# A change to a kernel

A Trainium2 kernel in Tile. Each change is traced through the code before it is run; then its result is given, and at the end why.

## The kernel

This version passes the check below. Parts that the changes do not touch are left out, as marked.

~~~python
from contextlib import ExitStack
import concourse.bass as bass
import concourse.tile as tile
from concourse import mybir
from concourse.masks import make_identity
from concourse._compat import with_exitstack
F32 = mybir.dt.float32
F32R = mybir.dt.float32r
BF16 = mybir.dt.bfloat16
I32 = mybir.dt.int32
AF = mybir.ActivationFunctionType
OP = mybir.AluOpType
AX = mybir.AxisListType
ENG = mybir.EngineType
PSUM = bass.MemoryType.PSUM
DRAM = bass.MemoryType.DRAM
P = 128
T = 4
Q = 19
# ... lines 20 to 24 left out
def bcast_rows(ap, n):
    return bass.AP(tensor=ap.tensor, offset=ap.offset, ap=[[0, P], [1, n]])
@with_exitstack
def tile_gps_layer(ctx: ExitStack, tc: tile.TileContext, a, out):
    nc = tc.nc
    x, src, dst = a["x"], a["src"], a["dst"]
    N, D = x.shape
    E = src.shape[0]
    F = a["W0_0"].shape[1]
    NE, _, FE = a["W1e"].shape
    DC, FC, EC = D // P, F // P, FE // P
    H = 8
    DK = D // H
    NB = -(-(N + 1) // P)
    NGRP = -(-NB // T)
    J = NB + 1
    W = D + 1
    GW = (0, W)
    def rows_of(b):
        return min(P, N - b * P)
    def blocks(g):
        return range(g * T, min(NB, g * T + T))
    def load_rows(tiles, bs, queue):
        whole = [b for b in bs if rows_of(b) == P]
        if whole:
            queue.dma_start(
                tiles[:, :len(whole)],
                x[whole[0] * P:(whole[-1] + 1) * P, :].rearrange("(t p) d -> p t d", p=P))
        for i, b in enumerate(bs):
            if (r := rows_of(b)) < P:
                nc.vector.memset(tiles[:, i], 0.0)
                if r > 0:
                    queue.dma_start(tiles[:r, i], x[b * P:b * P + r, :])
    const = ctx.enter_context(tc.tile_pool(name="const", bufs=1))
# ... lines 59 to 65 stand in the diff
    make_identity(nc, ident)
    ones = const.tile([P, P], F32, name="ones")
    nc.vector.memset(ones, 1.0)
    onesb = const.tile([P, P], BF16, name="onesb")
    nc.vector.memset(onesb, 1.0)
    eps = const.tile([P, 1], F32, name="eps")
    nc.vector.memset(eps, EPS)
    jmp = const.tile([P, P], I32, name="jmp")
    nc.gpsimd.iota(jmp, pattern=[[1, P]], base=0, channel_multiplier=-1)
    after = const.tile([P, P], BF16, name="after")
# ... lines 76 to 96 stand in the diff
        pl_ = p1.enter_context(tc.tile_pool(name="pl", bufs=2, space=PSUM))
        pt1 = p1.enter_context(tc.tile_pool(name="pt1", bufs=2, space=PSUM))
        pgm = p1.enter_context(tc.tile_pool(name="pgm", bufs=1, space=PSUM))
        NP = -(-NB // 2)
        full = max(d for d in range(1, P + 1) if E % d == 0)
        PER = E // full
        CS = PER // STEP
        with ExitStack() as samples:
            sp = samples.enter_context(tc.tile_pool(name="samples", bufs=1))
            dsts = sp.tile([P, PER], I32, name="dsts")
            nc.sync.dma_start(dsts[:full], dst.rearrange("(p k) -> p k", k=PER))
            smf = sp.tile([P, CS], F32, name="smf")
            nc.vector.tensor_copy(smf[:full], dsts[:full].rearrange("p (c s) -> p c s", s=STEP)[:, :, 0])
            edge_i = sp.tile([P, NB], I32, name="edge_i")
# ... lines 111 to 114 left out
            nc.vector.tensor_tensor(less[:full], smf[:full, None, :].to_broadcast([full, NB, CS]),
                                    edge[:full, :, None].to_broadcast([full, NB, CS]), op=OP.is_lt)
            cnt = sp.tile([P, NB], F32, name="cnt")
            nc.vector.tensor_reduce(cnt[:full], less[:full], AX.X, OP.add)
            pb = pt1.tile([P, 512], F32, name="tp")
            nc.tensor.matmul(pb[:1, :NB], ones[:full, :1], cnt[:full], start=True, stop=True)
            begin_f = sp.tile([1, NB], F32, name="begin_f")
            nc.vector.tensor_scalar(begin_f, pb[:1, :NB], -1.0, float(STEP), op0=OP.add, op1=OP.mult)
            begin = w1.tile([1, NB], I32, name="begin")
            nc.vector.tensor_scalar(begin, begin_f, 0.0, float(E - Q * P), op0=OP.max, op1=OP.min)
            row_i = sp.tile([P, NP, Q, 2], I32, name="row_i")
# ... lines 126 to 131 stand in the diff
            nc.vector.tensor_add(bsum, bsum, rowb[:, 2])
        wk = p1.enter_context(tc.tile_pool(name="work1", bufs=2))
        sm = p1.enter_context(tc.tile_pool(name="small", bufs=2))
        jdx_i = w1.tile([P, J, 2], I32, name="jdx_i")
        nc.gpsimd.iota(jdx_i, pattern=[[1, J], [0, 2]], base=64, channel_multiplier=0)
        jdx = w1.tile([P, J, 2], BF16, name="jdx")
        nc.vector.tensor_copy(jdx, jdx_i)
        mark = w1.tile([P, P], BF16, name="mark")
        nc.vector.tensor_scalar(mark, jmp, 0.0, float(BIG), op0=OP.is_equal, op1=OP.mult)
# ... lines 141 to 151 left out
        XB = 2
        xns = [w1.tile([P, T, W], F32, name=f"xn{k}") for k in range(XB)]
        for xn in xns:
            nc.vector.memset(xn[:, :, D:], 1.0)
        fits = w1.tile([P, NP, Q, 2], BF16, name="fits")
# ... lines 157 to 159 left out
        nc.tensor.matmul(gram[:, :2 * W - P], zeros[:, :P], zeros[:, :2 * W - P], start=True, stop=False)
        eds = w1.tile([P, NP, 2, 2, Q], I32, name="eds")
        if NB % 2:
            nc.vector.memset(eds[:, NP - 1, :, 1], 0)
        p1.enter_context(tc.manual_schedule(engines={ENG.PE, ENG.DVE, ENG.Activation, ENG.SP}))
        def load_nodes(g):
            load_rows(xns[g % XB][:, :, :D], blocks(g), nc.sync)
        def nodes(g):
            bs = blocks(g)
            n = len(bs)
            xn = xns[g % XB]
# ... lines 171 to 181 left out
            nc.scalar.activation(sd[:, :n], mv[:, :n, 1], AF.Sqrt, bias=eps)
# ... lines 183 to 185 left out
            nc.vector.scalar_tensor_tensor(off[:, :n], mv[:, :n, 0], -1.0, rs[:, :n], op0=OP.mult,
                                           op1=OP.mult)
            yield
            for i in range(n):
                nc.scalar.activation(xn[:, i, :D], xn[:, i, :D], AF.Identity, bias=off[:, i:i + 1],
                                     scale=rs[:, i:i + 1])
            part = sent[:, bs[0]:bs[-1] + 1]
            nc.scalar.copy(part[:, :, 0], xn[:, :n, :D])
            yield
            yield
            xnT = wk.tile([P, DC, T * P], F32, name="xnT", bufs=1)
            for c in range(DC):
                tp = pt1.tile([P, T * P], F32, name="tp")
                for i in range(n):
                    nc.tensor.transpose(tp[:, i * P:(i + 1) * P], xn[:, i, c * P:(c + 1) * P], ident)
                nc.scalar.copy(xnT[:, c, :n * P], tp[:, :n * P])
                yield
            nc.scalar.dma_start(xnT_d[:, :, bs[0] * P:(bs[-1] + 1) * P], xnT[:, :, :n * P])
            nc.vector.tensor_sub(part[:, :, 1], xn[:, :n, :D], part[:, :, 0].bitcast(F32))
            yield
            for i, b in enumerate(bs):
                for c in range(DC):
                    nc.tensor.matmul(gram[:, GW[c]:GW[c] + W - c * P], xn[:, i, c * P:(c + 1) * P],
                                     xn[:, i, c * P:], start=False,
                                     stop=(b == NB - 1 and c == DC - 1))
                yield
            if g + XB < NGRP:
# ... lines 213 to 226 stand in the diff
        def pairs(b, size):
            return slice(b * size, min(NP, b * size + size))
        def edges(k):
            s = pairs(k, PK)
            n = s.stop - s.start
            ed = eds[:, s].rearrange("p a k r q -> p (a k r q)")
            tmp = sm.tile([P, PK, 2, 2, Q], I32, name="tmp", bufs=1)
            blk = sm.tile([P, PK, 2, Q, 2], BF16, name="blk", bufs=1)
            loc = sm.tile([P, PK, 2, Q, 2], BF16, name="loc", bufs=1)
# ... lines 236 to 244 left out
            def tile_(name, dt=BF16, **kw):
                return flat(sm.tile([P, PK, Q, 2], dt, name=name, **kw)[:, :n])
# ... lines 247 to 257 left out
            nc.vector.scalar_tensor_tensor(half, ld, float(P // 2), own, op0=OP.is_ge, op1=OP.mult)
# ... lines 259 to 261 left out
            nc.vector.scalar_tensor_tensor(half, half, float(NB), bs_, op0=OP.mult, op1=OP.max)
            nc.vector.tensor_mul(swap, swap, up)
            yield
            key = sm.tile([P, PK, Q, 2], BF16, name="key")
            nc.vector.scalar_tensor_tensor(flat(key[:, :n]), half, 64.0, mask, op0=OP.add,
                                           op1=OP.mult)
            yield
            pay = sm.tile([P, PK, 2, Q, 2], BF16, name="pay")
            nc.vector.scalar_tensor_tensor(flat(pay[:, :n, 0]), ld, 1.0, swap, op0=OP.add, op1=OP.add)
            yield
            nc.vector.scalar_tensor_tensor(flat(pay[:, :n, 1]), ls, 1.0, swap, op0=OP.add,
# ... lines 273 to 275 left out
            nc.vector.tensor_scalar(base, up, float(CAP), float(1 - BIG), op0=OP.mult, op1=OP.add)
            facts[k] = key, pay, mask, own, base
        def of_batch(b):
            k, i = divmod(b, PK // PB)
            n = min(PB, NP - b * PB)
            key, pay, *rest = facts[k]
            s = slice(i * PB, i * PB + n)
            return n, key[:, s], pay[:, s], *(t[:, s] for t in rest)
        QS = [(q, min(Q, q + 4)) for q in range(0, Q, 4)]
        def rank_of(b, m):
            hot, sofar = hots[b]
            i, (q0, q1) = m // len(QS), QS[m % len(QS)]
            pp = pr.tile([P, 4, J * 2], F32, name="rk")
            h = hot[:, i].rearrange("p q j r -> p q (j r)")
            nc.tensor.matmul(pp[:, :q1 - q0], mark, h[:, q0:q1], start=True, stop=False)
            for q, d in ((2, 2),) if q0 == 0 else ((q0, 4),) if q1 - q0 == 4 else ((q0, 2), (q0 + 2, 1)):
                s, e = q // 2 - 1, max(1, d // 2)
                nc.tensor.matmul(
                    pp[:, q - q0:q - q0 + d].rearrange("p (s e) j -> p s e j", s=e), onesb,
                    sofar[:, i, s:s + e, None, :].to_broadcast([P, e, d // e, J * 2]),
# ... lines 296 to 299 left out
        def count(b):
# ... lines 301 to 311 left out
            nc.vector.tensor_add(sofar[:, :n], h[:, :n, 0:Q - 1:2], h[:, :n, 1:Q:2])
            yield
            for q in range(1, Q // 2):
# ... lines 315 to 318 left out
        def assign(b):
            n, key, pay, mask, own, base = of_batch(b)
            hot, _ = hots[b]
            rank = sm.tile([P, PB, Q, 2], F32, name="rank")
            for m in range(n * len(QS)):
                i, (q0, q1) = m // len(QS), QS[m % len(QS)]
                nc.vector.tensor_reduce(rank[:, i, q0:q1], ranks.pop((b, m)), AX.X, OP.max)
# ... lines 326 to 331 left out
            room = sm.tile([P, PB, Q, 2], F32, name="room")
            rm = flat(room[:, :n])
            fit = fits[:, pairs(b, PB)]
            nc.vector.scalar_tensor_tensor(rm, own, -float(P - CAP), rk, op0=OP.mult, op1=OP.add)
            yield
            nc.vector.scalar_tensor_tensor(flat(fit), rm, float(BIG + CAP), mask, op0=OP.is_lt,
                                           op1=OP.mult)
            nc.vector.tensor_add(rk, rk, base)
            yield
            slot = sm.tile([P, PB, Q, 2], BF16, name="slot")
            nc.vector.tensor_mul(flat(slot[:, :n]), rk, flat(fit))
            yield
            for i in range(n):
                routes = []
                for q0, q1 in QS:
# ... lines 347 to 349 left out
                    nc.vector.tensor_tensor(
                        route[:, :nq], iota2[:, None].to_broadcast([P, nq, P, 2]),
                        slot[:, i, q0:q1, None, :].to_broadcast([P, nq, P, 2]), op=OP.is_equal)
                    yield
                carries = []
                for q0, q1 in ((0, 8), (8, Q)):
                    carry = wk.tile([P, Q - 8, 2, J, 2], BF16, name="carry", bufs=3)
                    carries.append((q0, carry))
                    for k in range(2):
                        nc.vector.tensor_tensor(
                            carry[:, :q1 - q0, k], hot[:, i, q0:q1],
                            pay[:, i, k, q0:q1, None, :].to_broadcast([P, q1 - q0, J, 2]),
                            op=OP.mult)
                        yield
                pl = pl_.tile([P, 2, 2, J], F32, name="rt")
                lo, up_ = slice(0, CAP), slice(CAP, P)
                for r in range(2):
# ... lines 367 to 369 left out
                    for q in range(Q):
                        q0, carry = carries[q >= 8]
                        nc.tensor.matmul(pl[:, r], routes[q // 4][:, q % 4, :, r],
                                         carry[:, q - q0, :, :, r],
                                         start=(q == 0), stop=(q == Q - 1))
                    by_j = pl[:, r].rearrange("p k j -> p j k")
                    nc.scalar.copy(place[lo, w, w:J], by_j[lo, w:J])
                    if w + 1 < NB:
                        nc.scalar.copy(place[lo, w + 1:NB, w], by_j[lo, w + 1:NB])
                    nc.scalar.copy(place[up_, w, 0:w + 1], by_j[up_, 0:w + 1])
                    if w:
                        nc.scalar.copy(place[up_, 0:w, w], by_j[up_, 0:w])
# ... lines 382 to 387 stand in the diff
            nc.scalar.copy(gs[:, 0], gram[:, :W])
            nc.scalar.copy(gs[:, 1, P:], gram[:, GW[1]:GW[1] + W - P])
            yield
            tp = pt1.tile([P, 512], F32, name="tp")
# ... lines 392 to 397 stand in the diff
                for c in range(DC):
                    nc.tensor.matmul(pm[:, :D], gs[:, c, i * P:(i + 1) * P], wkv[:, c, :D],
                                     start=(c == 0), stop=(c == DC - 1))
                nc.scalar.copy(gk[:, i, :], pm[:, :D])
                yield
            pm = pt1.tile([P, 512], F32, name="tp")
            for c in range(DC):
                nc.tensor.matmul(pm[:1, :2 * D], gs[:, c, D:], wkv[:, c, :], start=(c == 0),
                                 stop=(c == DC - 1))
# ... lines 407 to 413 stand in the diff
            yield
            nc.vector.memset(vk, 0.0)
            for c in range(DC):
                cs = slice(c * P, (c + 1) * P)
                vs = slice(D + c * P, D + (c + 1) * P)
                pm = pt1.tile([P, 512], F32, name="tp")
                for i in range(DC):
                    nc.tensor.matmul(pm[:, :P], wkv[:, i, vs], gk[:, i, cs], start=(i == 0),
                                     stop=False)
                nc.tensor.matmul(pm[:, :P], plain[:, vs], bkv[:, cs], start=False, stop=False)
                nc.tensor.matmul(pm[:, :P], bkv[:, vs], biased[:, cs], start=False, stop=True)
                for h in range(P // DK):
                    s = slice(h * DK, (h + 1) * DK)
                    nc.scalar.mul(vk[s, c, s], pm[s, s], 1.0 / N)
                yield
            yield
            for c in range(DC):
                pm = pt1.tile([P, 512], F32, name="tp")
                nc.tensor.matmul(pm[:, :D], vk[:, c, :], wfc[:, c, :], start=True, stop=True)
                nc.scalar.copy(m1[:, c, :], pm[:, :D])
                yield
            yield
            for i in range(DC):
                pm = pt1.tile([P, 512], F32, name="tp")
                for c in range(DC):
                    nc.tensor.matmul(pm[:, :D], wq[:, c, i * P:(i + 1) * P], m1[:, c, :],
                                     start=(c == 0), stop=(c == DC - 1))
                nc.scalar.copy(wmix[:, i, :], pm[:, :D])
                yield
            pm = pt1.tile([P, 512], F32, name="tp")
            for c in range(DC):
                nc.tensor.matmul(pm[:1, :D], bq[:, c:c + 1], m1[:, c, :], start=(c == 0),
# ... lines 446 to 455 stand in the diff
        for _ in nodes(1):
            next(first_edges, None)
        for _ in first_edges:
# ... lines 459 to 464 stand in the diff
            ahead_ = count(b + 1) if b + 1 < NBAT else iter(())
            k = b // (PK // PB) + 1
# ... lines 467 to 472 stand in the diff
                next(more, None)
                if budget > 0:
                    next(left, None)
                    budget -= 1
            for _ in more:
                pass
            for _ in ahead_:
                next(left, None)
        for _ in left:
            pass
        kept = w1.tile([P, 1], F32, name="kept")
        nc.vector.tensor_reduce(kept, fits.rearrange("p a q r -> p (a q r)"), AX.X, OP.add)
# ... lines 485 to 490 stand in the diff
    degp = apool.tile([P, NB, NGRP], F32, name="degp")
    def products(pg, sums, adj, g, j):
        n = len(blocks(g))
        if j == 0:
            sums[g] = [pg.tile([P, T * P], F32, name=f"sum{c}") for c in range(DC)]
        for c in range(DC):
            for k in range(2):
                nc.tensor.matmul(sums[g][c][:, :n * P], sent[:, j, k, c * P:(c + 1) * P],
                                 adj[:, :n * P], start=(j == 0 and k == 0),
                                 stop=(j == NB - 1 and k == 1))
    steps = [(g, j) for g in range(NGRP) for j in range(NB)]
    def aggregate():
        with ExitStack() as s:
            hp = s.enter_context(tc.tile_pool(name="hots", bufs=4))
            ap = s.enter_context(tc.tile_pool(name="adj", bufs=4))
            pa = s.enter_context(tc.tile_pool(name="pa", bufs=4, space=PSUM))
            pg = s.enter_context(tc.tile_pool(name="pg", bufs=2, space=PSUM))
            s.enter_context(tc.manual_schedule(engines={ENG.PE, ENG.DVE, ENG.Activation}))
            hots, adjs, sums = {}, {}, {}
            def one_hots(t):
                g, j = steps[t]
                bs = blocks(g)
                n = len(bs)
                def compared(m, v0):
                    oh = hp.tile([P, m, P, 2], BF16, name=f"oh{m}")
                    nc.vector.tensor_tensor(
                        oh, iota2[:, None].to_broadcast([P, m, P, 2]),
                        place[:, j, v0:v0 + m, None, :].to_broadcast([P, m, P, 2]), op=OP.is_equal)
                    return oh
                hots[t] = (compared(n, bs[0]), compared(1, NB) if j in bs else None)
            def adjacency(t):
                g, j = steps[t]
                n = len(blocks(g))
                pt = pa.tile([P, T * P], F32, name="pt")
                oh, rest = hots.pop(t)
                for k, i in enumerate(blocks(g)):
                    cols = pt[:, k * P:(k + 1) * P]
# ... lines 528 to 531 left out
                    for m, (o, r) in enumerate(todo):
                        nc.tensor.matmul(cols, o[:, :, r], o[:, :, 1 - r], start=(m == 0),
# ... lines 534 to 538 left out
            def keep(t):
                g, j = steps[t]
                n = len(blocks(g))
# ... lines 542 to 545 left out
            for t in range(len(steps) + AH):
# ... lines 547 to 550 left out
                if t >= AH:
                    g, j = steps[t - AH]
                    keep(t - AH)
                    products(pg, sums, adjs.pop(t - AH), g, j)
                    if j == NB - 1:
                        n = len(blocks(g))
                        cols = slice(g * T * P, (g * T + n) * P)
                        nc.vector.tensor_copy(aggT[:, 0, cols], sums[g][0][:, :n * P])
                        nc.scalar.copy(aggT[:, 1, cols], sums[g][1][:, :n * P])
    def aggregate_any(first_conv):
        CE = E // P
        with tc.If(nc.values_load(misfit[0:1, 0:1], min_val=0, max_val=1) == 1), ExitStack() as s:
            wk = s.enter_context(tc.tile_pool(name="any", bufs=1))
            pp = s.enter_context(tc.tile_pool(name="pany", bufs=1, space=PSUM))
# ... lines 565 to 581 left out
            def column(load):
                for k in range(2):
                    ix = wk.tile([P, 2], I32, name="ix")
                    load(ix, k)
                    rowsv = wk.tile([P, W], F32, name="rowsv")
                    nc.gpsimd.indirect_dma_start(
                        out=rowsv, out_offset=None, in_=tab,
                        in_offset=bass.IndirectOffsetOnAxis(ap=ix[:, 1:2], axis=0))
                    to = wk.tile([P, 1], F32, name="to")
                    nc.vector.tensor_copy(to, ix[:, 0:1])
                    dg = wk.tile([P, P], F32, name="dg")
                    nc.vector.tensor_scalar(dg, ident, to, None, op0=OP.mult)
                    pt = pp.tile([P, P], F32, name="pt")
                    nc.tensor.matmul(pt, ones, dg, start=True, stop=True)
                    same = wk.tile([P, P], F32, name="same")
                    nc.vector.tensor_scalar(same, pt, to, None, op0=OP.is_equal)
                    pm = pp.tile([P, W], F32, name="pm")
                    nc.tensor.matmul(pm, same, rowsv, start=True, stop=True)
# ... lines 600 to 603 left out
                    at = wk.tile([P, 1], F32, name="at")
                    nc.vector.tensor_sub(at, spare, to)
                    nc.vector.tensor_mul(at, at, seen)
                    nc.vector.tensor_add(at, at, to)
                    at_i = wk.tile([P, 1], I32, name="at_i")
                    nc.vector.tensor_copy(at_i, at)
                    cur = wk.tile([P, W], F32, name="cur")
                    nc.gpsimd.indirect_dma_start(
                        out=cur, out_offset=None, in_=corr,
                        in_offset=bass.IndirectOffsetOnAxis(ap=at_i, axis=0))
                    nc.vector.tensor_add(cur, cur, pm)
                    nc.gpsimd.indirect_dma_start(
                        out=corr, out_offset=bass.IndirectOffsetOnAxis(ap=at_i, axis=0),
                        in_=cur, in_offset=None)
            def full_column(c):
                def load(ix, k):
                    for m, e in enumerate((dst, src) if k == 0 else (src, dst)):
                        nc.sync.dma_start(ix[:, m:m + 1],
                                          e[bass.ds(c * P, P)].rearrange("(p o) -> p o", o=1))
# ... lines 623 to 625 left out
            if E % P:
                def load(ix, k):
                    nc.vector.memset(ix, N)
                    for m, e in enumerate((dst, src) if k == 0 else (src, dst)):
                        nc.sync.dma_start(ix[:E % P, m:m + 1],
                                          e[CE * P:].rearrange("(p o) -> p o", o=1))
                column(load)
            for b in range(NB):
                v = wk.tile([P, W], F32, name="v2")
                nc.sync.dma_start(v, corr[b * P:(b + 1) * P, :])
                if first_conv:
                    for c in range(DC):
                        pt = pp.tile([P, P], F32, name="pt")
                        nc.tensor.transpose(pt, v[:, c * P:(c + 1) * P], ident)
                        nc.scalar.copy(aggT[:, c, b * P:(b + 1) * P], pt)
                    nc.vector.tensor_copy(deg[:, b:b + 1], v[:, D:])
                else:
                    base = wk.tile([P, D], F32, name="base")
                    nc.sync.dma_start(base, btab[b * P:(b + 1) * P, :])
                    nc.vector.scalar_tensor_tensor(base, v[:, :D], rdeg[:, b:b + 1], base,
                                                   op0=OP.mult, op1=OP.add)
                    nc.sync.dma_start(btab[b * P:(b + 1) * P, :], base)
            if not first_conv:
                nc.vector.memset(rdeg, 0.0)
# ... lines 650 to 727 stand in the diff
    bg2 = gc.tile([P, 2, NE], F32, name="bg2")
    nc.sync.dma_start(bg2, bcast_rows(a["bgate"], 2 * NE).rearrange("p (k e) -> p k e", e=NE))
    bg = gc.tile([P, NE], F32, name="bg")
    nc.vector.tensor_add(bg, bg2[:, 0], bg2[:, 1])
    first = gc.tile([P, T, NE], F32, name="first")
    for e in range(NE):
        nc.vector.memset(first[:, :, e], float(NE - e))
    lowest = gc.tile([P, T, NE], F32, name="lowest")
    nc.vector.memset(lowest, LOWEST)
    home_i = gc.tile([P, NE], I32, name="home_i")
# ... lines 738 to 740 left out
    tok_i = gc.tile([P, NB], I32, name="tok_i")
    nc.gpsimd.iota(tok_i, pattern=[[P, NB]], base=0, channel_multiplier=1)
    blank = gc.tile([P, W + 1], F32, name="blank")
    nc.vector.memset(blank, 0.0)
    bid = gc.tile([P, 1], I32, name="bid")
    nc.gpsimd.iota(bid, pattern=[[0, 1]], base=NB * P, channel_multiplier=1)
    nc.vector.tensor_copy(blank[:, W:], bid)
    nc.sync.dma_start(lists[NE * SPAN:, :], blank)
    ahead = gc.tile([P, NB + 1, NE], BF16, name="ahead")
    nc.vector.memset(ahead[:, 0], 0.0)
    plan = gc.tile([1, 2, TILES], I32, name="plan")
    ends = gc.tile([1, NE], I32, name="ends")
# ... lines 753 to 766 stand in the diff
            many = lp.tile([P, JL, T * P], BF16, name="many")
            nc.sync.dma_start(many[:, :, :n * P], adjd[g, :, j:j + JL, :n * P])
            loaded[g, j] = many
        def widen(t):
            g, j = steps[t]
            n = len(blocks(g))
            adj = ap.tile([P, T * P], F32R, name="adj2")
            from_ = loaded[g, j - j % JL][:, j % JL, :n * P]
            if t % 2:
                nc.scalar.copy(adj[:, :n * P], from_)
# ... lines 777 to 779 left out
        def gate(g):
            bs = blocks(g)
            n = len(bs)
            bt = wk.tile([P, T, D], F32, name="bt3")
            nc.sync.dma_start(
                bt[:, :n], btab[bs[0] * P:(bs[-1] + 1) * P, :].rearrange("(t p) d -> p t d", p=P))
            agT = wk.tile([P, DC, T * P], F32, name="agT")
            nc.vector.tensor_copy(agT[:, 0, :n * P], sums[g][0][:, :n * P])
            nc.scalar.copy(agT[:, 1, :n * P], sums[g][1][:, :n * P])
# ... lines 789 to 794 left out
            for i, b in enumerate(bs):
                pt = py.tile([P, 512], F32, name="py")
                for c in range(DC):
                    nc.tensor.transpose(pt[:, c * P:(c + 1) * P], agT[:, c, i * P:(i + 1) * P],
                                        ident)
                nc.vector.scalar_tensor_tensor(bt[:, i], pt[:, :D], rdeg[:, b:b + 1], bt[:, i],
                                               op0=OP.mult, op1=OP.add)
                yield
                nc.vector.bn_stats(st[:, i, :], bt[:, i])
                nc.vector.bn_aggr(mv[:, i, :], st[:, i, :])
                yield
            nc.sync.dma_start(
                summed[bs[0] * P:(bs[-1] + 1) * P, :].rearrange("(t p) d -> p t d", p=P), bt[:, :n])
            nc.scalar.activation(sd[:, :n], mv[:, :n, 1], AF.Sqrt, bias=eps)
            yield
            nc.vector.reciprocal(rs[:, :n], sd[:, :n])
            rows = wk.tile([P, T, 2, W + 1], F32, name="rows")
            for i in range(n):
                nc.vector.tensor_scalar(rows[:, i, 0, :D], bt[:, i], mv[:, i, 0:1], rs[:, i:i + 1],
                                        op0=OP.subtract, op1=OP.mult)
                yield
            nc.gpsimd.tensor_copy(rows[:, :n, 1, :D], rows[:, :n, 0, :D])
            nc.gpsimd.tensor_copy(rows[:, :n, :, W],
                                  tok_i[:, bs[0]:bs[-1] + 1, None].to_broadcast([P, n, 2]))
            yield
            yT = wk.tile([P, DC, T * P], F32, name="yT", bufs=1)
            for c in range(DC):
                tp = ps.tile([P, T * P], F32, name="tp")
                for i in range(n):
                    nc.tensor.transpose(tp[:, i * P:(i + 1) * P], rows[:, i, 0, c * P:(c + 1) * P],
                                        ident)
                nc.scalar.copy(yT[:, c, :n * P], tp[:, :n * P])
# ... lines 827 to 829 left out
            pl = py.tile([P, 512], F32, name="py")
# ... lines 831 to 834 left out
            nc.vector.tensor_tensor(lg[:, :n], pl[:, :n * NE].rearrange("p (t e) -> p t e", e=NE),
                                    bg[:, None, :].to_broadcast([P, n, NE]), op=OP.add)
# ... lines 837 to 871 left out
            pr = py.tile([P, 512], F32, name="py")
# ... lines 873 to 883 left out
            at = wk.tile([P, T, NE], F32, name="at")
            nc.vector.tensor_tensor(at[:, :n], pr[:, :n * NE].rearrange("p (t e) -> p t e", e=NE),
                                    home[:, None, :].to_broadcast([P, n, NE]), op=OP.add)
            place_f = wk.tile([P, 2, T], F32, name="place_f")
            place_i = wk.tile([P, 2, T], I32, name="place_i")
            for k in range(2):
                nc.vector.tensor_mul(pick[:, k, :n], pick[:, k, :n], at[:, :n])
            yield
            nc.vector.tensor_reduce(place_f[:, :, :n], pick[:, :, :n], AX.X, OP.add)
            nc.vector.tensor_copy(place_i[:, :, :n], place_f[:, :, :n])
            for i, b in enumerate(bs):
# ... lines 895 to 897 left out
                for k in range(2):
                    st_ = nc.gpsimd.indirect_dma_start(
                        out=lists,
                        out_offset=bass.IndirectOffsetOnAxis(ap=place_i[:r, k, i:i + 1], axis=0),
                        in_=rows[:r, i, k], in_offset=None)
                    tc.declare_no_dep(st_.ins, group="lists", reason="every row has its own place")
# ... lines 904 to 906 left out
        running = iter(())
        for t in range(len(steps) + AH):
            if t < len(steps):
                if steps[t][1] % JL == 0:
                    reload(t)
                widen(t)
            next(running, None)
            if t >= AH:
                g, j = steps[t - AH]
                products(pg, sums, adjs.pop(t - AH), g, j)
                if j == NB - 1:
                    for _ in running:
                        pass
                    running = gate(g)
        for _ in running:
            pass
        pn = py.tile([P, 512], F32, name="py")
# ... lines 924 to 927 left out
        til_i = wk.tile([1, NE], I32, name="til_i")
        nc.vector.tensor_scalar(til_i, num, float(P - 1), None, op0=OP.add)
# ... lines 930 to 933 left out
        nc.vector.tensor_tensor_scan(upto, til, ones[:1, :NE], 0.0, op0=OP.add, op1=OP.mult)
        num_i = wk.tile([1, TILES], I32, name="num_i")
# ... lines 936 to 939 left out
        nc.vector.tensor_tensor(past, num_f[:, :, None].to_broadcast([1, TILES, NE]),
                                upto[:, None, :].to_broadcast([1, TILES, NE]), op=OP.is_ge)
        who = wk.tile([1, TILES], F32, name="who")
        nc.vector.tensor_reduce(who, past, AX.X, OP.add)
        nc.vector.tensor_tensor(past, past, til[:, None, :].to_broadcast([1, TILES, NE]), op=OP.mult)
        gone = wk.tile([1, TILES], F32, name="gone")
        nc.vector.tensor_reduce(gone, past, AX.X, OP.add)
        nc.vector.tensor_scalar(plan[:, 0], who, float(NE - 1), None, op0=OP.min)
        nc.vector.tensor_sub(num_f, num_f, gone)
        nc.vector.tensor_scalar(who, who, float(SPAN), None, op0=OP.mult)
        nc.vector.scalar_tensor_tensor(num_f, num_f, float(P), who, op0=OP.mult, op1=OP.add)
        nc.vector.tensor_scalar(plan[:, 1], num_f, float(NE * SPAN), None, op0=OP.min)
        for e in range(NE):
            at = nc.sync.value_load(ends[0:1, e:e + 1], min_val=0, max_val=NE * SPAN - P)
            st = nc.sync.dma_start(lists[bass.ds(at, P), :], blank)
# ... lines 955 to 960 stand in the diff
    w2e = we.tile([P, NE, EC, D], F32, name="w2e")
    for e in range(NE):
        nc.scalar.dma_start(w1e[:, e], a["W1e"][e].rearrange("(c p) f -> p c f", p=P))
        nc.sync.dma_start(w2e[:, e], a["W2e"][e].rearrange("(c p) d -> p c d", p=P))
    b1c = we.tile([P, NE, FE], F32, name="b1c")
    nc.scalar.dma_start(b1c.rearrange("p e f -> p (e f)"), bcast_rows(b1row, NE * FE))
    b2c = we.tile([P, NE, D], F32, name="b2c")
    nc.sync.dma_start(b2c.rearrange("p e d -> p (e d)"), bcast_rows(a["b2e"], NE * D))
    with ExitStack() as p4:
        wk = p4.enter_context(tc.tile_pool(name="work4", bufs=4))
        pt4 = p4.enter_context(tc.tile_pool(name="pt4", bufs=2, space=PSUM))
        ph4 = p4.enter_context(tc.tile_pool(name="ph4", bufs=2, space=PSUM))
        po4 = p4.enter_context(tc.tile_pool(name="po4", bufs=2, space=PSUM))
        p4.enter_context(tc.manual_schedule(engines={ENG.PE, ENG.DVE, ENG.Activation, ENG.SP}))
        tiles, pre, hid, yTs = {}, {}, {}, {}
        def load(t):
            at = nc.sync.value_load(plan[0:1, 1, t:t + 1], min_val=0, max_val=NE * SPAN)
            row = wk.tile([P, W + 1], F32, name="row")
            ld = nc.sync.dma_start(row, lists[bass.ds(at, P), :])
# ... lines 980 to 982 left out
        def turn(t):
            row = tiles[t]
            tp = pt4.tile([P, DC, P], F32, name="tp4")
            for c in range(DC):
                nc.tensor.transpose(tp[:, c], row[:, c * P:(c + 1) * P], ident)
            yT = wk.tile([P, DC, P], F32, name="yT4")
            nc.scalar.copy(yT, tp)
            yTs[t] = yT
        def up(t):
            yT = yTs.pop(t)
            e = nc.tensor.value_load(plan[0:1, 0, t:t + 1], min_val=0, max_val=NE - 1)
            pm = ph4.tile([P, FE], F32, name="pm4")
            for c in range(DC):
                nc.tensor.matmul(pm, yT[:, c], w1e[:, bass.ds(e, 1), c, :].rearrange("p o f -> p (o f)"),
                                 start=(c == 0), stop=(c == DC - 1))
            e = nc.vector.value_load(plan[0:1, 0, t:t + 1], min_val=0, max_val=NE - 1)
            hb = wk.tile([P, FE], F32, name="hb")
            nc.vector.tensor_add(hb, pm, b1c[:, bass.ds(e, 1), :].rearrange("p o f -> p (o f)"))
            pre[t] = hb
        def hidden(t):
            hb = pre.pop(t)
            tp = ph4.tile([P, EC, P], F32, name="th4")
            for f in range(EC):
                nc.tensor.transpose(tp[:, f], hb[:, f * P:(f + 1) * P], ident)
            hT = wk.tile([P, EC, P], F32, name="hT4")
            nc.scalar.activation(hT, tp, AF.Relu)
            hid[t] = hT
        def down(t):
            hT, row = hid.pop(t), tiles.pop(t)
            e = nc.tensor.value_load(plan[0:1, 0, t:t + 1], min_val=0, max_val=NE - 1)
            po = po4.tile([P, D], F32, name="po4")
            for f in range(EC):
                nc.tensor.matmul(po, hT[:, f], w2e[:, bass.ds(e, 1), f, :].rearrange("p o d -> p (o d)"),
                                 start=(f == 0), stop=(f == EC - 1))
            e = nc.vector.value_load(plan[0:1, 0, t:t + 1], min_val=0, max_val=NE - 1)
            res = wk.tile([P, D], F32, name="res")
            nc.vector.tensor_add(res, po, b2c[:, bass.ds(e, 1), :].rearrange("p o d -> p (o d)"))
            to = wk.tile([P, 1], I32, name="to")
            nc.vector.tensor_copy(to, row[:, W:])
            nc.scalar.mul(res, res, row[:, D:W])
            nc.gpsimd.indirect_dma_start(
                out=summed, out_offset=bass.IndirectOffsetOnAxis(ap=to, axis=0),
                in_=res, in_offset=None, compute_op=OP.add)
# ... lines 1026 to 1072 left out
~~~

## The check

Each version is built for the chip and then run in the instruction-level simulator with its race detector on. The run must end, and the outputs must be finite and agree with the reference within bounds. A version can fail by a data race, a semaphore race, a deadlock, NaN or inf, wrong values, a read of memory that it has not written, or a refusal by the build. The simulator fills memory that was never written with NaN and refuses most reads of bytes that still belong to an earlier tile. Tile gives a tile its slot at its first write; tiles of one tag take their slots in the order in which the code first writes them, while other ready work may be reordered; a deadlock over slots is found when the kernel is built.

## Change 1, to the kernel above

~~~diff
--- before.py
+++ after.py
@@ -59,7 +59,9 @@
     dram = ctx.enter_context(tc.tile_pool(name="dram", bufs=1, space=DRAM))
     xnT_d = dram.tile([P, DC, NB * P], F32, name="xnT_d")
     btab = dram.tile([NB * P, D], F32, name="btab")
+    rdeg_d = dram.tile([NB * P], F32, name="rdeg_d")
     adjd = dram.tile([NGRP, P, NB, T * P], BF16, name="adjd")
+    b1row = dram.tile([NE * FE], F32, name="b1row")
     tab = dram.tile([NB * P, W], F32, name="tab")
     corr = dram.tile([(NB + 1) * P, W], F32, name="corr")
     ident = const.tile([P, P], F32, name="ident")
@@ -76,21 +78,23 @@
     nc.vector.tensor_scalar(after, jmp, 0.0, None, op0=OP.is_gt)
     before = const.tile([P, P], F32, name="before")
     nc.vector.tensor_scalar(before, jmp, 0.0, None, op0=OP.is_lt)
-    iota_i = const.tile([P, P], I32, name="iota_i")
+    spool_ctx = tc.tile_pool(name="sent", bufs=1, side="right")
+    spool = spool_ctx.__enter__()
+    sent = spool.tile([P, NB, 2, D], F32R, name="sent")
+    ppool_ctx = tc.tile_pool(name="place", bufs=1, side="right")
+    ppool = ppool_ctx.__enter__()
+    iota_i = ppool.tile([P, P], I32, name="iota_i")
     nc.gpsimd.iota(iota_i, pattern=[[1, P]], base=0, channel_multiplier=0)
-    iota1 = const.tile([P, P], BF16, name="iota1")
+    iota1 = ppool.tile([P, P], BF16, name="iota1")
     nc.vector.tensor_scalar(iota1, iota_i, 1.0, None, op0=OP.add)
-    place = const.tile([P, NB, J, 2], BF16, name="place")
-    iota2 = const.tile([P, P, 2], BF16, name="iota2")
+    place = ppool.tile([P, NB, J, 2], BF16, name="place")
+    iota2 = ppool.tile([P, P, 2], BF16, name="iota2")
     nc.vector.tensor_copy(iota2, iota1[:, :, None].to_broadcast([P, P, 2]))
     deg = const.tile([P, NB], F32, name="deg")
     rdeg = const.tile([P, NB], F32, name="rdeg")
     misfit = const.tile([1, 1], I32, name="misfit")
     wmix = const.tile([P, DC, D], F32, name="wmix")
-    bsum = const.tile([1, D], F32, name="bsum")
-    spool_ctx = tc.tile_pool(name="sent", bufs=1, side="right")
-    spool = spool_ctx.__enter__()
-    sent = spool.tile([P, NB, 2, D], F32R, name="sent")
+    bsumb = const.tile([P, D], F32, name="bsumb")
     with ExitStack() as p1:
         w1 = p1.enter_context(tc.tile_pool(name="wmix", bufs=1))
         pr = p1.enter_context(tc.tile_pool(name="pr", bufs=3, space=PSUM))
@@ -126,6 +130,7 @@
             nc.gpsimd.iota(row_i, pattern=[[2, NP], [0, Q], [1, 2]], base=0, channel_multiplier=0)
             row = w1.tile([P, NP, Q, 2], BF16, name="row")
             nc.vector.tensor_copy(row, row_i)
+            bsum = bsumb[:1]
             rowb = sp.tile([1, 3, D], F32, name="rowb")
             nc.scalar.dma_start(rowb, a["brow"])
             nc.vector.tensor_add(bsum, rowb[:, 0], rowb[:, 1])
@@ -213,14 +218,13 @@
                 load_nodes(g + XB)
         for g in range(2):
             load_nodes(g)
-        for w in range(NB):
-            at = nc.sync.value_load(begin[0:1, w:w + 1], min_val=0, max_val=E - Q * P)
-            for k, e in enumerate((dst, src)):
-                nc.sync.dma_start(eds[:, w // 2, k, w % 2],
-                                  e[bass.ds(at, Q * P)].rearrange("(p q) -> p q", q=Q))
-            if w == 7:
-                for g in range(2, XB):
-                    load_nodes(g)
+        windows = iter(range(NB))
+        def load_edges(n):
+            for w, _ in zip(windows, range(n)):
+                at = nc.sync.value_load(begin[0:1, w:w + 1], min_val=0, max_val=E - Q * P)
+                for k, e in enumerate((dst, src)):
+                    nc.sync.dma_start(eds[:, w // 2, k, w % 2],
+                                      e[bass.ds(at, Q * P)].rearrange("(p q) -> p q", q=Q))
         PB, PK = 2, 4
         NBAT = -(-NP // PB)
         facts, hots, ranks = {}, {}, {}
@@ -382,6 +386,8 @@
                     nc.scalar.copy(place[up_, w, NB:J], by_j[up_, NB:J])
         def mixing():
             x0, x1 = (xns[k].rearrange("p t w -> p (t w)") for k in range(2))
+            b1p = x1[:, :NE * EC]
+            nc.scalar.dma_start(b1p, a["b1e"].rearrange("p e c -> p (e c)"))
             gs, m1 = (x0[:, :DC * n].rearrange("p (c d) -> p c d", c=DC) for n in (W, D))
             vk = x0[:, DC * W:DC * W + D].rearrange("p (c k) -> p c k", c=DC)
             gk, plain = x1[:, :DC * D].rearrange("p (c d) -> p c d", c=DC), x1[:1, DC * D:DC * D + 2 * D]
@@ -392,6 +398,12 @@
             nc.tensor.transpose(tp[:, :P], gs[:, 0, P:D], ident)
             nc.scalar.copy(gs[:, 1, :P], tp[:, :P])
             yield
+            yield
+            tp = pt1.tile([P, 512], F32, name="tp")
+            nc.tensor.transpose(tp[:NE * EC, :P], b1p, ident)
+            b1t = x0[:NE * EC, DC * W + D:DC * W + D + P]
+            nc.scalar.copy(b1t, tp[:NE * EC, :P])
+            nc.scalar.dma_start(b1row.rearrange("(k p) -> k p", p=P), b1t)
             yield
             for i in range(DC):
                 pm = pt1.tile([P, 512], F32, name="tp")
@@ -407,7 +419,7 @@
             nc.scalar.copy(plain, pm[:1, :2 * D])
             yield
             yield
-            biased = x0[:1, DC * W + D:DC * W + 2 * D]
+            biased = x0[:1, :D]
             nc.vector.scalar_tensor_tensor(biased, bkv[:, :D], float(N), plain[:, :D], op0=OP.mult,
                                            op1=OP.add)
             yield
@@ -446,10 +458,16 @@
                                  stop=(c == DC - 1))
             yield
             nc.vector.tensor_add(bsum, bsum, pm[:1, :D])
+            yield
+            yield
+            pm = pt1.tile([P, 512], F32, name="tp")
+            nc.tensor.matmul(pm[:, :D], ones[:1, :], bsum, start=True, stop=True)
+            nc.scalar.copy(bsumb, pm[:, :D])
         def chained(*parts):
             for part in parts:
                 yield from part
         EARLY = 2
+        load_edges(PK * 2)
         for _ in nodes(0):
             pass
         first_edges = edges(0)
@@ -459,6 +477,7 @@
             pass
         for _ in count(0):
             pass
+        load_edges(PK * 2)
         left = chained(*(nodes(g) for g in range(EARLY, NGRP)), mixing())
         per_round = -(-(NGRP - EARLY) * 26 // max(1, NBAT - 2))
         for b in range(NBAT):
@@ -467,6 +486,7 @@
             more = edges(k) if b % (PK // PB) == 0 and k * PK < NP else iter(())
             next(ahead_, None)
             next(more, None)
+            load_edges(PK)
             budget = per_round
             for _ in assign(b):
                 next(ahead_, None)
@@ -485,6 +505,17 @@
         pm = pt1.tile([P, 512], F32, name="tp")
         nc.tensor.matmul(pm[:1, :1], ones[:, :1], kept, start=True, stop=True)
         nc.vector.tensor_scalar(misfit, pm[:1, :1], float(E), None, op0=OP.not_equal)
+    wpool_ctx = tc.tile_pool(name="wgnn", bufs=1)
+    wpool = wpool_ctx.__enter__()
+    weights = {}
+    for name in ("W0_0", "W1_0", "W0_1", "W1_1"):
+        k, f = a[name].shape
+        weights[name] = wpool.tile([P, k // P, f], F32, name="w" + name)
+        nc.gpsimd.dma_start(weights[name], a[name].rearrange("(c p) f -> p c f", p=P))
+    bh2 = wpool.tile([P, 2, FC], F32, name="bh2")
+    nc.gpsimd.dma_start(bh2, a["bh"])
+    bh = wpool.tile([P, FC], F32, name="bh")
+    nc.gpsimd.tensor_add(bh, bh2[:, 0], bh2[:, 1])
     apool_ctx = tc.tile_pool(name="agg", bufs=1)
     apool = apool_ctx.__enter__()
     aggT = apool.tile([P, DC, NB * P], F32, name="aggT")
@@ -650,78 +681,82 @@
     aggregate()
     nc.vector.tensor_reduce(deg, degp, AX.X, OP.add)
     aggregate_any(True)
+    ppool_ctx.__exit__(None, None, None)
+    JL = 7
+    lp_ctx = tc.tile_pool(name="reload", bufs=2, side="right")
+    lp = lp_ctx.__enter__()
     with ExitStack() as p2:
-        w2 = p2.enter_context(tc.tile_pool(name="wgnn", bufs=1))
         wk = p2.enter_context(tc.tile_pool(name="work2", bufs=2))
-        ps = p2.enter_context(tc.tile_pool(name="ps", bufs=2, space=PSUM))
+        ph = p2.enter_context(tc.tile_pool(name="ph", bufs=4, space=PSUM))
         py = p2.enter_context(tc.tile_pool(name="py", bufs=2, space=PSUM))
-        w = {}
-        for name in ("W0_0", "W1_0", "W0_1", "W1_1"):
-            k, f = a[name].shape
-            w[name] = w2.tile([P, k // P, f], F32, name="w" + name)
-            nc.sync.dma_start(w[name], a[name].rearrange("(c p) f -> p c f", p=P))
-        bh2 = w2.tile([P, 2, FC], F32, name="bh2")
-        nc.sync.dma_start(bh2, a["bh"])
-        bh = w2.tile([P, FC], F32, name="bh")
-        nc.vector.tensor_add(bh, bh2[:, 0], bh2[:, 1])
+        p2.enter_context(tc.manual_schedule(engines={ENG.PE, ENG.DVE, ENG.Activation}))
+        w = weights
+        loads = {}
+        def load_group(g):
+            bs = blocks(g)
+            cols = slice(bs[0] * P, (bs[-1] + 1) * P)
+            xnT = wk.tile([P, DC, T * P], F32, name="xnT2")
+            nc.sync.dma_start(xnT[:, :, :len(bs) * P], xnT_d[:, :, cols])
+            loads[g] = xnT
+        load_group(0)
         nc.vector.tensor_scalar(rdeg, deg, 1.0, None, op0=OP.max)
         nc.vector.reciprocal(rdeg, rdeg)
+        pd = py.tile([P, 512], F32, name="pz")
+        nc.tensor.transpose(pd[:NB, :P], rdeg, ident)
+        rdT = wk.tile([P, T * P], F32, name="hT0", bufs=1)[:NB, :P]
+        nc.vector.tensor_copy(rdT, pd[:NB, :P])
+        nc.sync.dma_start(rdeg_d.rearrange("(b p) -> b p", p=P), rdT)
         for g in range(NGRP):
             bs = blocks(g)
             n = len(bs)
             cols = slice(bs[0] * P, (bs[-1] + 1) * P)
-            bt = wk.tile([P, T, D], F32, name="bt")
+            xnT = loads.pop(g)
+            rd = wk.tile([P, T * P], F32, name="rd", bufs=1)
+            nc.sync.dma_start(rd[:, :n * P], bcast_rows(rdeg_d[cols], n * P))
+            bt = wk.tile([P, T, D], F32, name="bt", bufs=1)
             load_rows(bt, bs, nc.sync)
-            xnT = wk.tile([P, DC, T * P], F32, name="xnT2")
-            nc.sync.dma_start(xnT[:, :, :n * P], xnT_d[:, :, cols])
-            pd = py.tile([P, 512], F32, name="pd")
-            for i, b in enumerate(bs):
-                dg = wk.tile([P, P], F32, name="dg")
-                nc.vector.tensor_scalar(dg, ident, rdeg[:, b:b + 1], None, op0=OP.mult)
-                nc.tensor.matmul(pd[:, i * P:(i + 1) * P], ones, dg, start=True, stop=True)
+            if g + 1 < NGRP:
+                load_group(g + 1)
+            pm = [ph.tile([P, 512], F32, name="mm") for _ in range(FC)]
+            for f in range(FC):
+                for c in range(DC):
+                    nc.tensor.matmul(pm[f][:, :n * P], w["W0_0"][:, c, f * P:(f + 1) * P],
+                                     xnT[:, c, :n * P], start=(c == 0), stop=False)
             for c in range(DC):
-                nc.vector.tensor_mul(aggT[:, c, cols], aggT[:, c, cols], pd[:, :n * P])
+                nc.vector.tensor_mul(aggT[:, c, cols], aggT[:, c, cols], rd[:, :n * P])
+            nc.vector.tensor_tensor(bt[:, :n], bt[:, :n], bsumb[:, None, :].to_broadcast([P, n, D]),
+                                    op=OP.add)
             hT = [wk.tile([P, T * P], F32, name=f"hT{f}", bufs=1) for f in range(FC)]
             for f in range(FC):
-                fs = slice(f * P, (f + 1) * P)
-                pm = ps.tile([P, 512], F32, name="mm")
                 for c in range(DC):
-                    nc.tensor.matmul(pm[:, :n * P], w["W0_0"][:, c, fs], xnT[:, c, :n * P],
-                                     start=(c == 0), stop=False)
-                for c in range(DC):
-                    nc.tensor.matmul(pm[:, :n * P], w["W1_0"][:, c, fs], aggT[:, c, cols],
-                                     start=False, stop=(c == DC - 1))
-                nc.scalar.activation(hT[f][:, :n * P], pm[:, :n * P], AF.Relu, bias=bh[:, f:f + 1])
+                    nc.tensor.matmul(pm[f][:, :n * P], w["W1_0"][:, c, f * P:(f + 1) * P],
+                                     aggT[:, c, cols], start=False, stop=(c == DC - 1))
+                nc.scalar.activation(hT[f][:, :n * P], pm[f][:, :n * P], AF.Relu, bias=bh[:, f:f + 1])
             for i, b in enumerate(bs):
                 ts = slice(i * P, (i + 1) * P)
+                pb = py.tile([P, 512], F32, name="pb")
+                for c in range(DC):
+                    nc.tensor.matmul(pb[:, :D], xnT[:, c, ts], wmix[:, c, :],
+                                     start=(c == 0), stop=False)
+                for f in range(FC):
+                    nc.tensor.matmul(pb[:, :D], hT[f][:, ts], w["W0_1"][:, f, :], start=False,
+                                     stop=(f == FC - 1))
+                nc.vector.tensor_add(bt[:, i], bt[:, i], pb[:, :D])
                 pz = py.tile([P, 512], F32, name="pz")
                 for f in range(FC):
                     nc.tensor.matmul(pz[:, :D], hT[f][:, ts], w["W1_1"][:, f, :], start=(f == 0),
                                      stop=(f == FC - 1))
                 nc.scalar.copy(sent[:, b, 0], pz[:, :D])
                 nc.vector.tensor_sub(sent[:, b, 1], pz[:, :D], sent[:, b, 0].bitcast(F32))
-                pb = ps.tile([P, 512], F32, name="pb")
-                for f in range(FC):
-                    nc.tensor.matmul(pb[:, :D], hT[f][:, ts], w["W0_1"][:, f, :], start=(f == 0),
-                                     stop=False)
-                for c in range(DC):
-                    nc.tensor.matmul(pb[:, :D], xnT[:, c, ts], wmix[:, c, :],
-                                     start=False, stop=False)
-                nc.tensor.matmul(pb[:, :D], ones[:1, :], bsum, start=False, stop=True)
-                nc.vector.tensor_add(bt[:, i], bt[:, i], pb[:, :D])
             nc.sync.dma_start(btab[cols, :].rearrange("(t p) d -> p t d", p=P), bt[:, :n])
     apool_ctx.__exit__(None, None, None)
+    wpool_ctx.__exit__(None, None, None)
     aggregate_any(False)
     SPAN = NB * P + P
     TILES = (2 * N) // P + NE
     lists = dram.tile([NE * SPAN + P, W + 1], F32, name="lists")
     summed = dram.tile([NB * P + P, D], F32, name="summed")
-    b1row = dram.tile([NE * FE], F32, name="b1row")
     sync = mybir.DependencyInfo(mybir.DependencyClass.Sync, mybir.DependencyReason.DATA)
-    nc.scalar.dma_start(
-        b1row.rearrange("(k p) -> k p", p=P),
-        bass.AP(tensor=a["b1e"].tensor, offset=a["b1e"].offset,
-                ap=[[1, NE * EC], [NE * EC, P], [1, 1]]).rearrange("k p o -> k (p o)"))
     gc = ctx.enter_context(tc.tile_pool(name="gate", bufs=1))
     wg = gc.tile([P, DC, NE], F32, name="wg")
     nc.sync.dma_start(wg, a["Wg"].rearrange("(c p) e -> p c e", p=P))
@@ -753,14 +788,12 @@
     listed = []
     with ExitStack() as p3:
         wk = p3.enter_context(tc.tile_pool(name="work3", bufs=2))
-        lp = p3.enter_context(tc.tile_pool(name="reload", bufs=2))
         ap = p3.enter_context(tc.tile_pool(name="adj2", bufs=5))
         pg = p3.enter_context(tc.tile_pool(name="pg2", bufs=2, space=PSUM))
         ps = p3.enter_context(tc.tile_pool(name="ps3", bufs=2, space=PSUM))
         py = p3.enter_context(tc.tile_pool(name="py3", bufs=2, space=PSUM))
         p3.enter_context(tc.manual_schedule(engines={ENG.PE, ENG.DVE, ENG.Activation}))
         adjs, sums, loaded = {}, {}, {}
-        JL = 7
         def reload(t):
             g, j = steps[t]
             n = len(blocks(g))
@@ -955,6 +988,7 @@
             tc.declare_no_dep(st.ins, group="lists", reason="rows behind each list")
             tc.add_to_no_dep_group("lists", st.ins)
             listed.append(st)
+    lp_ctx.__exit__(None, None, None)
     spool_ctx.__exit__(None, None, None)
     we = ctx.enter_context(tc.tile_pool(name="wexp", bufs=1, side="right"))
     w1e = we.tile([P, NE, DC, FE], F32, name="w1e")
~~~

### Trace

1. Hunks in order.
- 59: adds DRAM tiles `rdeg_d` and `b1row` (the latter moved up).
- 76: `sent` pool opened earlier; new right-side pool `place` holds `iota_i`, `iota1`, `place`, `iota2`; `bsum` [1,D] becomes `bsumb` [P,D].
- 126: `bsum = bsumb[:1]`.
- 213: edge loads into `eds` become `load_edges(n)` over the iterator `windows`.
- 382: `b1p = x1[:, :NE*EC]`, DMA of `b1e` into `xns[1]`.
- 392: transposes `b1p` into PSUM tag `tp`, copies to `b1t` in `x0`, DMA to `b1row`.
- 407: `biased` moves to `x0[:1, :D]`.
- 446: `bsum` broadcast by matmul into `bsumb`; `load_edges(8)` before `nodes(0)`.
- 459: `load_edges(8)` after `count(0)`.
- 467: `load_edges(4)` in each batch.
- 485: weights and `bh` loaded early in pool `wgnn`, by GpSimd.
- 650: pools `place`/`reload` reordered; p2 rewritten (tags `mm` ×4, `pz`, `pb`, `hT0`, `rd`, `bt`); old `b1row` DMA removed.
- 753: `reload` pool and `JL` removed from p3.
- 955: `lp_ctx` closed.

2. Sizes. `GW = (0, W)` and `gs[:, 0, P:D]` transposed as one P×P block give DC = 2, D = 256, W = 257. `xns[k]` rows hold T·W = 1028 floats. NB is not printed. `jdx_i` uses base 64 and `rank_of` allocates `[P, 4, J*2]` F32 in one bank, so J·2·4 ≤ 512 gives J ≤ 64 and NB ≤ 63. The old loop tests `w == 7`, and `JL = 7` slices `j:j+JL` with no clamp, so NB is a multiple of 7.

3. `load_edges`: does each call load n windows? The line is `for w, _ in zip(windows, range(n))`. Python's `zip` draws from its first argument first. After n pairs it takes one more item from `windows`, then finds `range(n)` exhausted and stops. That extra item is discarded.
- Call 1, n = 8: loads w = 0..7, discards 8.
- Call 2, n = 8: loads 9..16, discards 17.
- Batch 0, n = 4: loads 18..21, discards 22.
- Batch 1: loads 23..26, discards 27.
- Batch 2: loads 28..31, discards 32, and so on, every fifth window.
For any NB ≥ 9, window 8 is never written. A multiple of 7 above 8 is at least 14, so this holds unless NB = 7. With NB = 7, `per_round` would divide by `max(1, NBAT-2)` with NBAT = 2 and `left` would contain no `nodes` group, which does not fit the printed machinery. NB ≥ 14 is taken.

4. Who else writes `eds[:, 4, k, 0]` (w = 8)? The only other printed write is `nc.vector.memset(eds[:, NP - 1, :, 1], 0)` for odd NB. It covers only r = 1 of the last pair, so window 8 has no writer.

5. Who reads it? `edges(k)` forms `ed = eds[:, s].rearrange("p a k r q -> p (a k r q)")` with `s = pairs(k, PK)`.
- `edges(0)` covers pairs 0..3, windows 0..7, all loaded by call 1. It is clean.
- `edges(1)` covers pairs 4..7, windows 8..15. It is created at b = 0, where `k = 0 // 2 + 1 = 1`, `b % 2 == 0` and `4 < NP`, and it is started by `next(more, None)`.
The instructions that read `ed` are in lines 236 to 244, which are left out. The printed view spans the whole slice, window 8 included. So in batch 0 the vector engine reads 2·19 I32 words per partition that nothing in this tile wrote.

6. Timing of later windows, as a second question. `edges(2)` starts at b = 2 and needs windows 16..23. Before it, calls 1, 2 and batches 0 and 1 have consumed windows up to 27, so ordering is adequate. Windows 17 and 22 are missing. These are later instances of the same fault.

7. Which class of failure? `eds` belongs to `w1` and is allocated after pool `samples` closes, but `w1` is a separate pool opened before it. The bytes are therefore either fresh or held by an earlier tile. If held by an earlier tile, the read is refused. If fresh, they hold the NaN fill read as I32, which is an integer and not a float NaN. Carried on, those edges would drop out of `fits`, so `kept` ≠ E, `misfit` = 1, and `aggregate_any` might rebuild the sums. The check lists a read of memory not written as a failure in itself, and that read comes before any such recovery.

8. `b1p` against `gk`: is it overwritten before use? `b1p = x1[:, :NE*EC]` overlaps `gk = x1[:, :512]`. In code order the DMA writes it, the transpose reads it, and only then does the `gk[:, i, :]` copy loop run. All are accesses to tile `xn1`, so Tile orders them. The DMA follows the last `nodes` reads of `xns[1]`, because `mixing()` is chained after them. The shape of `a["b1e"]` is not printed.

9. `b1t` occupies columns 514+256 = 770 to 898, below 1028, and is clear of `vk` at 514..770. This is the place the old `biased` held, which explains its move.

10. `biased = x0[:1, :D]` lies inside `gs` (columns 0..514). The last read of `gs` is the `plain` matmul, which comes before it. `m1` covers columns 0..512 and is written after the `vk` loop, whose last matmul reads `biased[:, cs]`. The overlap is in sequence and does no harm.

11. `bsumb`. The matmul reads row 0 and writes PSUM. `nc.scalar.copy(bsumb, pm[:, :D])` then writes all 128 rows after the matmul. In p2 it is added once to `bt`, replacing the removed `ones[:1, :]`×`bsum` matmul. The sum is the same.

12. p2 PSUM. `mm` has 4 banks, and `pz` and `pb` have 2 each, for 8 in total. `pm` holds FC tiles live at once, which needs FC ≤ 4; F is not printed. Each `pm[f]` has its own bank, so one group's `start=True` clears no other group's bits. `pd` under tag `pz` is released after the copy to `rdT`.

13. `rdT` uses tag `hT0` with bufs 1 and the same shape as `hT[0]`. It is released after the DMA to `rdeg_d`, which depends on no `hT`, so no cycle forms. `rd` is read from `rdeg_d` through `bcast_rows`, on the same tensor with the same offset as the write. Tag `xnT2` with two slots holds groups g and g+1, and for its slot the g+1 load waits on the readers of g−1.

14. Pools and space. On the right side the order is `sent`, `place` (closed), `reload` (closed), then `sent` closed. On the left, `agg` closes before `wgnn`. Both are nested correctly. `place` and `iota2` have no printed use after `aggregate_any(True)`. The weights now live through `aggregate()`; the SBUF total cannot be formed without NB and F. The GpSimd DMAs are F32 to F32, and `tensor_add` on GpSimd touches SBUF only, so both are legal.

15. Weighing. Steps 8 to 14 found no fault on the printed lines. A refusal for space remains possible but is unsupported. The dropped windows of step 3 are certain on every schedule. They are met in batch 0, when `edges(1)` reads `eds[:, 4, :, 0]`. The forecast is a read of unwritten memory. Wrong values, or a pass through the `misfit` fallback, are less likely outcomes.

Verdict before the run: it reads memory that it has not written, or goes out of bounds (chance of passing: 10 in 100).

### Result

The version read memory that it had not written, or went out of bounds.

~~~text
RuntimeError: Attempt to read data for sbuf tensor eds_179 (id: 45) accessed memory that's partially uninitialized
~~~

## Trying a fix

Step 3 of the trace found this fault, and step 5 the read that meets it: `eds_179` is the tile `eds`, left partly unwritten where `zip(windows, range(n))` discards window 8 after the first call. A repair must draw a window only when the count still allows one.

~~~diff
--- before.py
+++ after.py
@@ -221,5 +221,5 @@
         windows = iter(range(NB))
         def load_edges(n):
-            for w, _ in zip(windows, range(n)):
+            for _, w in zip(range(n), windows):
                 at = nc.sync.value_load(begin[0:1, w:w + 1], min_val=0, max_val=E - Q * P)
                 for k, e in enumerate((dst, src)):
~~~

With `range(n)` first, an exhausted count ends the loop before `windows` is touched, so the calls load 0 to 7, 8 to 15, then four per batch. `edges(2)` needs windows 16 to 23, which batches 0 and 1 supply before batch 2; each later group of eight likewise arrives in time. The last call merely ends early. The remaining risk is a second fault hidden until now, in the space total or in the rewritten second phase, which the trace found clean. Chance of passing: 85 in 100.

The patched version passed the check.

The patched version passed in the build and the simulator, and was not run on a chip. That confirms the cause and bears out that no second fault stops the check. The patch cures the fault: every window is loaded, with no added order, and the split of the loads into `load_edges` calls stays whole. It gives up nothing, and the printed code shows no other `zip` over a shared iterator to mend. The try says that only the last call ends early. In fact the calls ask together for at least 16 windows more than `NB`, so more than one of the last calls can find `windows` empty and load nothing, which does no harm.

## Why change 1 failed

The deciding rule is Python's: `zip` draws from its arguments in the order written, and an item already drawn from a shared iterator is lost when a later argument is then found exhausted. Before the change, `for w in range(NB)` drew from no second argument and loaded every window.

On a chip those bytes would be stale data used as edge indices; whether the `misfit` path through `aggregate_any` would restore the result rests on left-out lines and is not run.

The trace in hindsight. The trace's forecast was right, and steps 3 to 5 decided it; the dropped windows recount correctly. Step 13 misstates an offset: `bcast_rows(rdeg_d[cols], n * P)` starts at the group's first column, so for g ≥ 1 it does not have the offset of the write, which covers all of `rdeg_d`; this does no harm. Step 2's multiple of 7 and step 3's NB ≥ 14 were inferred; the message shows that a dropped window exists, so NB ≥ 9. Step 5 rested on left-out lines, step 8 on an unprinted shape. The result settles step 7: the read is refused as uninitialized before any fallback. The patched version differs from the failing one in the `zip` line alone, so its pass closes the doubts on FC in step 12 and on space in step 14 for the build and the simulator.

To carry over. When a load loop is split into several calls that share one iterator, list by hand the indices each call consumes, and, where `zip` sets the bound, check that it takes the bounded `range` before the shared iterator. Then match the loaded indices against the slice each consumer reads.
